# A change to a kernel

A Trainium2 kernel in Tile for eight cores. Each change is traced through the code before it is run; then its result is given, and at the end why.

## The inputs

From the reference program:

~~~python
kernel_name = 'mk_prb_d1_jaxref_r8_76b629'
~~~

The reference program's inputs, by name, type and shape, before any split over the cores:

~~~text
L0_attn_x: bfloat16 [16, 256, 128]
L0_attn_Wq: bfloat16 [128, 128]
L0_attn_bq: bfloat16 [128]
L0_attn_Wk: bfloat16 [128, 128]
L0_attn_bk: bfloat16 [128]
L0_attn_Wv: bfloat16 [128, 128]
L0_attn_bv: bfloat16 [128]
L0_attn_Wo: bfloat16 [128, 128]
L0_attn_bo: bfloat16 [128]
L0_attn_rel_emb: bfloat16 [32, 16]
L0_ffn_router_weight: bfloat16 [8, 128]
L0_ffn_router_bias: bfloat16 [8]
L0_ffn_gate_up_proj: bfloat16 [8, 512, 128]
L0_ffn_gate_up_proj_bias: bfloat16 [8, 512]
L0_ffn_down_proj: bfloat16 [8, 128, 256]
L0_ffn_down_proj_bias: bfloat16 [8, 128]
~~~

## The kernel

This version passes the check below.

~~~python
import math
import ml_dtypes
import numpy as np
import concourse.bass as bass
from concourse import mybir
from concourse.dve_ops import TENSOR_ADD_SAT
from concourse.libnrt import (
    TRN2_NUM_CORES_PER_NODE,
    PhysicalAddress,
    get_dma_mask_from_physical,
    logical_to_physical_core_id,
)
ACT = mybir.ActivationFunctionType
ALU = mybir.AluOpType
AX = mybir.AxisListType
F32 = mybir.dt.float32
BF = mybir.dt.bfloat16
H, HD, D, N, T = 16, 8, 128, 256, 512
E, I = 8, 256
SCALE = HD ** -0.5
ALPHA, LIMIT = 1.702, 7.0
SILU_CAP = ALPHA * LIMIT / (1.0 + math.exp(-ALPHA * LIMIT))
NEG = -1e30
EPS = 1e-5
LIFT = 75.0
NCORES = 8
NODE = TRN2_NUM_CORES_PER_NODE
def input_shard_spec():
    return {"L0_attn_x": (("core_a", "core_b", "hbm"), None, None)}
def _one_hot():
    n = np.arange(N)
    large = 16 + (
        np.log(np.maximum(n, 1).astype(np.float32) / 16) / math.log(128 / 16) * 16
    ).astype(np.int32)
    bucket = np.where(n < 16, n, np.minimum(large, 31))
    table = np.zeros((32, 384), np.float32)
    table[bucket, n + 127] = 1.0
    return table.astype(ml_dtypes.bfloat16)
def _constants():
    c = np.zeros((128, 524), np.float32)
    c[:, 0:128] = np.eye(128)
    c[:, 128:256] = np.eye(128)[:, ::-1]
    for r in range(128):
        h = r // 8
        c[r, 256 + 128 * (h // 8) + 64 + h % 8] = -1.0
    for r in range(64):
        c[r, 512 + r // 8] = 1.0
    for i in range(8):
        c[64 + i, 512 + i] = 1.0
        c[64 + i, 522:524] = 1.0
    return c.astype(ml_dtypes.bfloat16)
def _arms(arm):
    rank = arm.logical % NCORES
    base = arm.logical - rank
    phys = [
        logical_to_physical_core_id(base + r, arm.node_id_4, trn_type="TRN2")
        for r in range(NCORES)
    ]
    masks = [0] + [get_dma_mask_from_physical(phys[r], phys[0]) for r in range(1, NCORES)]
    return rank, phys, masks
def kernel(tc, ins, outs):
    nc = tc.nc
    x = ins["L0_attn_x"]
    xf = x[:, :, :].flatten_outer_dims()
    out = outs[0]
    gu = ins["L0_ffn_gate_up_proj"][:, :, :].flatten_outer_dims()
    dn = ins["L0_ffn_down_proj"][:, :, :].flatten_outer_dims()
    const_d = nc.inline_tensor(_constants(), name="constants")
    onehot_d = nc.inline_tensor(_one_hot(), name="rel_onehot")
    tz = nc.dram_tensor("rel_rows", [H, 384], BF)
    cd = nc.dram_tensor("combine_rows", [E, T], BF)
    with (
        tc.sbuf_pool(name="sb", bufs=1) as sb,
        tc.sbuf_pool(name="work", bufs=3) as wk,
        tc.psum_pool(name="psS", bufs=2) as psS,
        tc.psum_pool(name="psF", bufs=2) as psF,
        tc.psum_pool(name="psO", bufs=1) as psO,
        tc.psum_pool(name="psY", bufs=1) as psY,
        tc.manual_schedule(engines={mybir.EngineType.Activation, mybir.EngineType.Pool}),
    ):
        st = sb.tile([64, 128], BF, name="st")
        nc.vector.memset(st[:], 0.0)
        xt = sb.tile([128, 4, 128], BF, name="xt")
        nc.sync.dma_start(out=xt[:], in_=xf.rearrange("(p t) d -> p t d", t=4))
        con = sb.tile([128, 524], BF, name="con")
        nc.scalar.dma_start(out=con[:], in_=const_d[:, :])
        eps = sb.tile([128, 1], F32, name="eps")
        nc.vector.memset(eps[:], EPS)
        warm = sb.tile([128, 1], F32, name="warm")
        nc.scalar.activation(warm[:], eps[:], ACT.Sqrt)
        rel = sb.tile([32, H], BF, name="rel")
        nc.gpsimd.dma_start(out=rel[:], in_=ins["L0_attn_rel_emb"][:, :])
        oneh = sb.tile([32, 384], BF, name="oneh")
        nc.gpsimd.dma_start(out=oneh[:], in_=onehot_d[:, :])
        for i, b in enumerate(("bq", "bk")):
            nc.scalar.dma_start(out=st[41 + i:42 + i, :], in_=ins["L0_attn_" + b][:].rearrange("(o d) -> o d", o=1))
        wst = sb.tile([128, 4, 128], BF, name="wst")
        for i, w in enumerate(("Wq", "Wk", "Wv", "Wo")):
            (nc.sync if i < 2 else nc.scalar).dma_start(out=wst[:, i, :], in_=ins["L0_attn_" + w][:, :])
        nc.gpsimd.dma_start(
            out=st[0:32, :],
            in_=ins["L0_ffn_gate_up_proj_bias"][:, :].rearrange("e (t p) -> (e t) p", p=128),
        )
        nc.gpsimd.dma_start(out=st[32:40, :], in_=ins["L0_ffn_router_weight"][:, :])
        nc.gpsimd.dma_start(out=st[40:41, :], in_=ins["L0_attn_bv"][:].rearrange("(o d) -> o d", o=1))
        guT = sb.tile([128, E * 2 * I], BF, name="guT")
        for i in range(4):
            nc.sync.dma_start_transpose(
                out=guT[:, i * 1024:(i + 1) * 1024], in_=gu[i * 1024:(i + 1) * 1024, :]
            )
        dnT = sb.tile([128, 2, E * 128], BF, name="dnT")
        nc.sync.dma_start_transpose(out=dnT[:], in_=dn)
        ident, flip = con[:, 0:128], con[:, 128:256]
        ones = sb.tile([1, 128], BF, name="ones")
        nc.vector.memset(ones[:], 1.0)
        zero = sb.tile([128, 1], BF, name="zero")
        nc.vector.memset(zero[:], 0.0)
        wp = sb.tile([128, 2, 2, 128], BF, name="wp")
        nc.vector.memset(wp[:], 0.0)
        va = sb.tile([128, 4, H, HD + 1], BF, name="va")
        nc.vector.memset(va[:, :, :, HD], 1.0)
        tsb = sb.tile([H, 384], BF, name="tsb")
        nc.vector.memset(tsb[:, 0:127], NEG)
        stats = sb.tile([128, 4, 6], F32, name="stats")
        mv = sb.tile([128, 4, 2], F32, name="mv")
        for t in range(4):
            nc.vector.bn_stats(stats[:, t, :], xt[:, t, :])
        for t in range(4):
            nc.vector.bn_aggr(mv[:, t, :], stats[:, t, :])
        rstd = sb.tile([128, 4], F32, name="rstd")
        nc.scalar.activation(rstd[:], mv[:, :, 1], ACT.Sqrt, bias=eps[:])
        nc.scalar.activation(warm[:], eps[:], ACT.Exp)
        nc.vector.reciprocal(rstd[:], rstd[:])
        xn = sb.tile([128, 4, 128], BF, name="xn")
        for t in range(4):
            nc.vector.tensor_scalar(
                xn[:, t, :], xt[:, t, :], mv[:, t, 0:1], rstd[:, t:t + 1], op0=ALU.subtract, op1=ALU.mult
            )
        pt = psF.tile([H, 384], F32, name="pt", tag="F")
        nc.tensor.matmul(pt[:], lhsT=rel[:], rhs=oneh[:], start=True, stop=True)
        tmx = sb.tile([H, 1], F32, name="tmx")
        nc.vector.tensor_reduce(tmx[:], pt[:, 127:383], axis=AX.X, op=ALU.max)
        nc.vector.tensor_scalar(tsb[:, 127:384], pt[:, 127:384], tmx[:], SCALE, op0=ALU.subtract, op1=ALU.mult)
        nc.gpsimd.dma_start(out=tz[:, :], in_=tsb[:])
        bt = sb.tile([128, H, 256], BF, name="bt")
        for m in range(4):
            src = bass.AP(tensor=tz, offset=4 * 384 * m, ap=[[1, 128], [384, 4], [1, 256]])
            nc.gpsimd.dma_start(out=bt[:, 4 * m:4 * m + 4, :], in_=src)
        rb = sb.tile([128, E], BF, name="rb")
        nc.gpsimd.dma_start(
            out=rb[:], in_=ins["L0_ffn_router_bias"][:].rearrange("(o e) -> o e", o=1).broadcast_to([128, E])
        )
        db = sb.tile([E, 128], BF, name="db")
        nc.gpsimd.dma_start(out=db[:], in_=ins["L0_ffn_down_proj_bias"][:, :])
        bo = sb.tile([1, 128], BF, name="bo")
        nc.gpsimd.dma_start(out=bo[:], in_=ins["L0_attn_bo"][:].rearrange("(o d) -> o d", o=1))
        xnT = sb.tile([128, T], BF, name="xnT")
        px = psF.tile([128, T], BF, name="px", tag="F")
        for t in range(4):
            nc.tensor.transpose(px[:, t * 128:(t + 1) * 128], xn[:, t, :], ident)
        nc.vector.tensor_copy(
            xnT[:].rearrange("d (p t) -> d t p", t=4), px[:].rearrange("d (t p) -> d t p", t=4)
        )
        wT = sb.tile([128, 4, 128], BF, name="wT")
        pw = psF.tile([128, 4, 128], BF, name="pw", tag="F")
        for i in range(4):
            nc.tensor.transpose(pw[:, i, :], wst[:, i, :], ident)
        nc.scalar.copy(wT[:], pw[:])
        nc.vector.tensor_copy(wp[:, :, :, 0:64], pw[:, 0:2, :].rearrange("p w (a c) -> p w a c", a=2))
        pst = psF.tile([128, 2, 64], BF, name="pst", tag="F")
        nc.tensor.transpose(pst[:, 0, :], st[:], con[0:64, 0:64])
        nc.tensor.transpose(pst[0:64, 1, :], st[:, 64:128], con[0:64, 0:64])
        cols = sb.tile([128, 43], F32, name="cols")
        nc.vector.tensor_copy(cols[:], pst[:, 0, 0:43])
        mask = sb.tile([128, 12], F32, name="mask")
        nc.vector.tensor_copy(mask[:], con[:, 512:524])
        nc.vector.tensor_copy(mask[0:64, 8:12:2], pst[0:64, 0, 41:43])
        nc.vector.tensor_copy(mask[0:64, 9:12:2], pst[0:64, 1, 41:43])
        colb = sb.tile([128, 9], BF, name="colb")
        nc.vector.tensor_copy(colb[:], pst[:, 0, 32:41])
        gb = sb.tile([128, 32], F32, name="gb")
        nc.vector.tensor_scalar(gb[:], cols[:, 0:32], ALPHA, None, op0=ALU.mult)
        ub = sb.tile([128, 32], F32, name="ub")
        nc.vector.tensor_scalar(ub[:], cols[:, 0:32], 1.0, None, op0=ALU.add)
        qk = sb.tile([128, 2, T], BF, name="qk")
        qT = sb.tile([128, 2, T], BF, name="qT")
        kT = sb.tile([128, 2, T], BF, name="kT")
        km = sb.tile([128, 8, 2, T], BF, name="km")
        pqk = psS.tile([128, 2, 512], F32, name="pqk", tag="S")
        for w in (1, 0):
            nc.tensor.matmul(pqk[:, w, :], lhsT=wT[:, w, :], rhs=xnT[:], start=True, stop=True)
        for w in (1, 0):
            nc.scalar.activation(qk[:, w, :], pqk[:, w, :], ACT.Identity, bias=cols[:, 41 + w:42 + w])
        kx = sb.tile([128, 2, T], BF, name="kx")
        pk = sb.tile([128, 2, T], BF, name="pk")
        top1 = sb.tile([128, T], BF, name="top1")
        def bound(b):
            c = slice(b * N, (b + 1) * N)
            for j, (op, init) in enumerate(((ALU.max, NEG), (ALU.min, -NEG))):
                nc.vector.tensor_tensor_scan(
                    kx[:, j, c], zero[:].broadcast_to([128, N]), qk[:, 1, c], init, op0=ALU.add, op1=op
                )
            nc.vector.tensor_tensor(pk[:, :, c], kx[:, :, c], qk[:, 0:1, c].broadcast_to([128, 2, N]), op=ALU.mult)
            nc.vector.tensor_tensor(top1[:, c], pk[:, 0, c], pk[:, 1, c], op=ALU.max)
        def shift(b):
            c = slice(b * N, (b + 1) * N)
            psh = psF.tile([128, 2, N], F32, name="psh", tag="F")
            for a in range(2):
                nc.tensor.matmul(
                    psh[:, a, :], lhsT=con[:, 256 + 128 * a:384 + 128 * a], rhs=top1[:, c], start=True, stop=True
                )
            nc.scalar.activation(qT[64:72, :, c], psh[64:72], ACT.Copy, bias=LIFT)
        def one_head(eng, i, a, b):
            c = slice(b * N, (b + 1) * N)
            if eng is nc.vector:
                eng.tensor_scalar(km[:, i, a, c], kT[:, a, c], mask[:, i:i + 1], None, op0=ALU.mult)
            else:
                eng.tensor_tensor(km[:, i, a, c], kT[:, a, c], mask[:, i:i + 1].broadcast_to([128, N]), op=ALU.mult)
        def project(a):
            pq = psS.tile([128, 2, 512], F32, name="pq", tag="S")
            nc.tensor.matmul(pq[:, 1, :], lhsT=wp[:, 1, a, :], rhs=xnT[:], start=True, stop=True)
            nc.tensor.matmul(pq[:, 0, :], lhsT=wp[:, 0, a, :], rhs=xnT[:], start=True, stop=True)
            nc.scalar.activation(kT[:, a, :], pq[:, 1, :], ACT.Identity, bias=mask[:, 10 + a:11 + a])
            nc.scalar.activation(qT[:, a, :], pq[:, 0, :], ACT.Identity, bias=mask[:, 8 + a:9 + a])
        bound(0)
        project(0)
        project(1)
        shift(0)
        for i in range(8):
            one_head(nc.vector, i, 0, 0)
        for b in range(2):
            for i in range(8):
                one_head(nc.gpsimd, i, 1, b)
        pv = psF.tile([128, 4, 128], F32, name="pv", tag="F")
        for t in range(4):
            nc.tensor.matmul(pv[:, t, :], lhsT=xnT[:, t * 128:(t + 1) * 128], rhs=wT[:, 2, :], start=True, stop=True)
        nc.vector.tensor_copy(
            va[:, :, :, 0:HD], pv[:].rearrange("p t (h e) -> p t h e", h=H)
        )
        u1 = sb.tile([128, 16, T], BF, name="u1")
        sg = sb.tile([128, 16, T], BF, name="sg")
        ups = [(e, i) for e in range(E) for i in range(2)]
        def up(step):
            e, i = ups[step]
            pu = psF.tile([128, T], F32, name="pu", tag="F")
            col = e * 2 * I + I + i * 128
            nc.tensor.matmul(pu[:], lhsT=guT[:, col:col + 128], rhs=xnT[:], start=True, stop=True)
            jc = e * 4 + 2 + i
            nc.vector.custom_op(
                TENSOR_ADD_SAT, out=u1[:, step, :], in0=pu[:],
                in1=ub[:, jc:jc + 1].broadcast_to([128, T]), s0=LIMIT + 1.0, s1=1.0 - LIMIT,
            )
        def weigh(step):
            nc.gpsimd.tensor_tensor(u1[:, step, :], u1[:, step, :], cb[:, ups[step][0], :], op=ALU.mult)
        def gate(step, pg):
            e, i = ups[step]
            col = e * 2 * I + i * 128
            nc.tensor.matmul(pg, lhsT=guT[:, col:col + 128], rhs=xnT[:], start=True, stop=True)
            jc = e * 4 + i
            nc.scalar.activation(sg[:, step, :], pg, ACT.Silu, bias=gb[:, jc:jc + 1], scale=ALPHA)
        def down(step):
            e, i = ups[step]
            nc.vector.tensor_scalar(sg[:, step, :], sg[:, step, :], SILU_CAP, None, op0=ALU.min)
            ac = wk.tile([128, T], BF, name="ac", tag="ac")
            nc.vector.tensor_tensor(ac[:], sg[:, step, :], u1[:, step, :], op=ALU.mult)
            for t in range(4):
                nc.tensor.matmul(
                    y[:, t, :], lhsT=ac[:, t:T:4], rhs=dnT[:, i, e * 128:(e + 1) * 128],
                    start=False, stop=(step == 15 and t == 3),
                )
        pr = psF.tile([128, 4, E], F32, name="pr", tag="F")
        for t in range(4):
            nc.tensor.matmul(pr[:, t, :], lhsT=xnT[:, t * 128:(t + 1) * 128], rhs=colb[:, 0:8], start=True, stop=True)
        lg = sb.tile([128, 4, E], F32, name="lg")
        nc.vector.tensor_tensor(lg[:], pr[:], rb[:].unsqueeze(1).broadcast_to([128, 4, E]), op=ALU.add)
        top = sb.tile([128, 4, 8], F32, name="top")
        for t in range(4):
            nc.vector.max(top[:, t, :], lg[:, t, :])
        sel = sb.tile([128, 4, E], F32, name="sel")
        nc.vector.tensor_tensor(sel[:], lg[:], top[:, :, 3:4].broadcast_to([128, 4, E]), op=ALU.is_ge)
        le = sb.tile([128, 4, E], F32, name="le")
        nc.vector.tensor_tensor(le[:], lg[:], top[:, :, 0:1].broadcast_to([128, 4, E]), op=ALU.subtract)
        ee = sb.tile([128, 4, E], F32, name="ee")
        nc.scalar.activation(ee[:], le[:], ACT.Exp)
        nc.vector.tensor_tensor(ee[:], ee[:], sel[:], op=ALU.mult)
        es = sb.tile([128, 4], F32, name="es")
        nc.vector.reduce_sum(es[:], ee[:], axis=AX.X)
        nc.vector.reciprocal(es[:], es[:])
        cmb = sb.tile([128, 4, E], BF, name="cmb")
        nc.vector.tensor_tensor(cmb[:], ee[:], es[:].unsqueeze(2).broadcast_to([128, 4, E]), op=ALU.mult)
        pc = psF.tile([E, T], BF, name="pc", tag="F")
        for t in range(4):
            nc.tensor.transpose(pc[:, t * 128:(t + 1) * 128], cmb[:, t, :], ident)
        cT = sb.tile([E, T], BF, name="cT")
        nc.vector.tensor_copy(cT[:], pc[:])
        cS = sb.tile([E, T], BF, name="cS")
        nc.vector.tensor_scalar(cS[:], cT[:], 1.0 / ALPHA, None, op0=ALU.mult)
        nc.sync.dma_start(out=cd[:, :], in_=cS[:])
        cb = sb.tile([128, E, T], BF, name="cb")
        for j in range(2):
            nc.sync.dma_start(
                out=cb[:, 4 * j:4 * j + 4, :],
                in_=bass.AP(tensor=cd, offset=4 * j * T, ap=[[0, 128], [T, 4], [1, T]]),
            )
        bound(1)
        shift(1)
        for i in range(8):
            one_head(nc.vector, i, 0, 1)
        pb = psF.tile([1, 128], F32, name="pb", tag="F")
        nc.tensor.matmul(pb[:], lhsT=colb[:, 8:9], rhs=wT[:, 3, :], start=True, stop=True)
        brow = sb.tile([1, 128], BF, name="brow")
        nc.vector.tensor_tensor(brow[:], pb[:], bo[:], op=ALU.add)
        y = psY.tile([128, 4, 128], F32, name="y")
        for t in range(4):
            nc.tensor.matmul(y[:, t, :], lhsT=cT[:, t:T:4], rhs=db[:], start=(t == 0), stop=False)
        for t in range(4):
            nc.tensor.matmul(y[:, t, :], lhsT=ones[:], rhs=brow[:], start=False, stop=False)
        oT = sb.tile([128, T], BF, name="oT")
        step = 0
        for b in range(2):
            q0 = b * N
            o = psO.tile([128, 2, H, HD + 1], F32, name="o", tag="O")
            for hp in range(8):
                s = psS.tile([128, 2, 512], F32, name="s", tag="S")
                for j in range(2):
                    h = 2 * hp + j
                    a, i = h // 8, h % 8
                    nc.tensor.matmul(s[:, j, 0:256], lhsT=flip, rhs=bt[:, h, :], start=True, stop=False)
                    nc.tensor.matmul(s[:, j, 256:384], lhsT=flip, rhs=bt[:, h, 0:128], start=False, stop=False)
                for j in range(2):
                    h = 2 * hp + j
                    a, i = h // 8, h % 8
                    nc.tensor.matmul(
                        s[:, j, 0:256], lhsT=km[:, i, a, q0:q0 + 128], rhs=qT[:, a, q0:q0 + N], start=False, stop=False
                    )
                    nc.tensor.matmul(
                        s[:, j, 256:384], lhsT=km[:, i, a, q0 + 128:q0 + N], rhs=qT[:, a, q0 + 128:q0 + N],
                        start=False, stop=True,
                    )
                p = wk.tile([128, 2, 384], BF, name="p", tag="P")
                nc.scalar.activation(p[:], s[:, :, 0:384], ACT.Exp)
                up(step)
                weigh(step)
                step += 1
                for j in range(2):
                    h = 2 * hp + j
                    v0, v1 = va[:, 2 * b, h, :], va[:, 2 * b + 1, h, :]
                    nc.tensor.matmul(o[:, 0, h, :], lhsT=p[:, j, 0:128], rhs=v0, start=True, stop=True)
                    nc.tensor.matmul(o[:, 1, h, :], lhsT=p[:, j, 128:256], rhs=v0, start=True, stop=False)
                    nc.tensor.matmul(o[:, 1, h, :], lhsT=p[:, j, 256:384], rhs=v1, start=False, stop=True)
            rl = wk.tile([128, 2, H], F32, name="rl", tag="rl")
            nc.vector.reciprocal(rl[:], o[:, :, :, HD])
            on = wk.tile([128, 2, H, HD], BF, name="on", tag="on")
            nc.vector.tensor_tensor(
                on[:], o[:, :, :, 0:HD], rl[:].unsqueeze(3).broadcast_to([128, 2, H, HD]), op=ALU.mult
            )
            po = psF.tile([128, N], BF, name="po", tag="F")
            for t in range(2):
                nc.tensor.transpose(po[:, t * 128:(t + 1) * 128], on[:, t, :, :].rearrange("p h e -> p (h e)"), ident)
            nc.vector.tensor_copy(oT[:, q0:q0 + N], po[:])
        for t in range(4):
            nc.tensor.matmul(y[:, t, :], lhsT=oT[:, t:T:4], rhs=wT[:, 3, :], start=False, stop=False)
        for step in range(16):
            if step % 2 == 0:
                pg = psS.tile([128, 2, 512], F32, name="pg2", tag="S")
                for k in range(2):
                    gate(step + k, pg[:, k, :])
            down(step)
        every = sb.tile([128, NCORES, 4, 128], BF, name="every")
        mine = sb.tile([128, 4, 128], BF, name="mine")
        nc.gpsimd.memset(every[:], 0.0)
        nc.vector.tensor_tensor(mine[:], y[:], xt[:], op=ALU.add)
        with tc.collective(replica_groups=[list(range(NCORES))], shared_outs=[every[:]], sems=1) as cc:
            (recv,) = cc.sems
            for arm in tc.SwitchCoreId([mybir.EngineType.Pool], n=4 * NODE):
                rank, phys, masks = _arms(arm)
                if rank:
                    to = PhysicalAddress.from_phys(phys[0])
                    cc.remote_dma(
                        every[:, rank], mine[:], remote_sem=recv, pid=to.pnc, routing_id=to.rid,
                        dma_engine_mask=masks[rank],
                    )
                else:
                    cc.wait_entry_barrier(synchronizes=[every[:]])
                    cc.wait_inc(recv, sum(bin(k).count("1") for k in masks), acquire=[every[:]])
        of = out[:, :, :].flatten_outer_dims().rearrange("(r p t) d -> p r t d", p=128, t=4)
        nc.scalar.dma_start(out=of[:, 0], in_=mine[:])
        nc.sync.dma_start(out=of[:, 1:NCORES], in_=every[:, 1:NCORES])
~~~

## The check

Each version is built for the chip and then run in the instruction-level simulator with its race detector on. The run must end, and the outputs must be finite and agree with the reference within bounds. A version can fail by a data race, a semaphore race, a deadlock, NaN or inf, wrong values, a read of memory that it has not written, or a refusal by the build. The simulator fills memory that was never written with NaN and refuses most reads of bytes that still belong to an earlier tile. Tile gives a tile its slot at its first write; tiles of one tag take their slots in the order in which the code first writes them, while other ready work may be reordered; a deadlock over slots is found when the kernel is built.

## Change 1, to the kernel above

~~~diff
--- before.py
+++ after.py
@@ -60,6 +60,9 @@
     return rank, phys, masks
 def kernel(tc, ins, outs):
     nc = tc.nc
+    pe, act, dve, pool = (
+        mybir.EngineType.PE, mybir.EngineType.Activation, mybir.EngineType.DVE, mybir.EngineType.Pool,
+    )
     x = ins["L0_attn_x"]
     xf = x[:, :, :].flatten_outer_dims()
     out = outs[0]
@@ -69,6 +72,8 @@
     onehot_d = nc.inline_tensor(_one_hot(), name="rel_onehot")
     tz = nc.dram_tensor("rel_rows", [H, 384], BF)
     cd = nc.dram_tensor("combine_rows", [E, T], BF)
+    def row(ap):
+        return ap[:].rearrange("(o d) -> o d", o=1)
     with (
         tc.sbuf_pool(name="sb", bufs=1) as sb,
         tc.sbuf_pool(name="work", bufs=3) as wk,
@@ -76,33 +81,37 @@
         tc.psum_pool(name="psF", bufs=2) as psF,
         tc.psum_pool(name="psO", bufs=1) as psO,
         tc.psum_pool(name="psY", bufs=1) as psY,
-        tc.manual_schedule(engines={mybir.EngineType.Activation, mybir.EngineType.Pool}),
+        tc.manual_schedule(engines={pe, act, dve, pool}),
     ):
         st = sb.tile([64, 128], BF, name="st")
         nc.vector.memset(st[:], 0.0)
+        eps = sb.tile([128, 1], F32, name="eps")
+        nc.vector.memset(eps[:], EPS)
         xt = sb.tile([128, 4, 128], BF, name="xt")
         nc.sync.dma_start(out=xt[:], in_=xf.rearrange("(p t) d -> p t d", t=4))
         con = sb.tile([128, 524], BF, name="con")
         nc.scalar.dma_start(out=con[:], in_=const_d[:, :])
-        eps = sb.tile([128, 1], F32, name="eps")
-        nc.vector.memset(eps[:], EPS)
-        warm = sb.tile([128, 1], F32, name="warm")
-        nc.scalar.activation(warm[:], eps[:], ACT.Sqrt)
         rel = sb.tile([32, H], BF, name="rel")
         nc.gpsimd.dma_start(out=rel[:], in_=ins["L0_attn_rel_emb"][:, :])
         oneh = sb.tile([32, 384], BF, name="oneh")
         nc.gpsimd.dma_start(out=oneh[:], in_=onehot_d[:, :])
-        for i, b in enumerate(("bq", "bk")):
-            nc.scalar.dma_start(out=st[41 + i:42 + i, :], in_=ins["L0_attn_" + b][:].rearrange("(o d) -> o d", o=1))
         wst = sb.tile([128, 4, 128], BF, name="wst")
-        for i, w in enumerate(("Wq", "Wk", "Wv", "Wo")):
-            (nc.sync if i < 2 else nc.scalar).dma_start(out=wst[:, i, :], in_=ins["L0_attn_" + w][:, :])
+        nc.sync.dma_start(out=wst[:, 0, :], in_=ins["L0_attn_Wq"][:, :])
+        nc.sync.dma_start(out=wst[:, 1, :], in_=ins["L0_attn_Wk"][:, :])
+        nc.scalar.dma_start(out=st[41:42, :], in_=row(ins["L0_attn_bq"]))
+        nc.scalar.dma_start(out=st[42:43, :], in_=row(ins["L0_attn_bk"]))
+        warm = sb.tile([128, 1], F32, name="warm")
+        nc.scalar.activation(warm[:], eps[:], ACT.Sqrt)
+        nc.scalar.dma_start(out=wst[:, 2, :], in_=ins["L0_attn_Wv"][:, :])
         nc.gpsimd.dma_start(
             out=st[0:32, :],
             in_=ins["L0_ffn_gate_up_proj_bias"][:, :].rearrange("e (t p) -> (e t) p", p=128),
         )
         nc.gpsimd.dma_start(out=st[32:40, :], in_=ins["L0_ffn_router_weight"][:, :])
-        nc.gpsimd.dma_start(out=st[40:41, :], in_=ins["L0_attn_bv"][:].rearrange("(o d) -> o d", o=1))
+        nc.gpsimd.dma_start(out=st[40:41, :], in_=row(ins["L0_attn_bv"]))
+        rb = sb.tile([128, E], BF, name="rb")
+        nc.gpsimd.dma_start(out=rb[:], in_=row(ins["L0_ffn_router_bias"]).broadcast_to([128, E]))
+        nc.sync.dma_start(out=wst[:, 3, :], in_=ins["L0_attn_Wo"][:, :])
         guT = sb.tile([128, E * 2 * I], BF, name="guT")
         for i in range(4):
             nc.sync.dma_start_transpose(
@@ -129,45 +138,46 @@
             nc.vector.bn_aggr(mv[:, t, :], stats[:, t, :])
         rstd = sb.tile([128, 4], F32, name="rstd")
         nc.scalar.activation(rstd[:], mv[:, :, 1], ACT.Sqrt, bias=eps[:])
-        nc.scalar.activation(warm[:], eps[:], ACT.Exp)
-        nc.vector.reciprocal(rstd[:], rstd[:])
-        xn = sb.tile([128, 4, 128], BF, name="xn")
-        for t in range(4):
-            nc.vector.tensor_scalar(
-                xn[:, t, :], xt[:, t, :], mv[:, t, 0:1], rstd[:, t:t + 1], op0=ALU.subtract, op1=ALU.mult
-            )
         pt = psF.tile([H, 384], F32, name="pt", tag="F")
         nc.tensor.matmul(pt[:], lhsT=rel[:], rhs=oneh[:], start=True, stop=True)
-        tmx = sb.tile([H, 1], F32, name="tmx")
-        nc.vector.tensor_reduce(tmx[:], pt[:, 127:383], axis=AX.X, op=ALU.max)
-        nc.vector.tensor_scalar(tsb[:, 127:384], pt[:, 127:384], tmx[:], SCALE, op0=ALU.subtract, op1=ALU.mult)
+        tmx = sb.tile([H, 2], F32, name="tmx")
+        nc.vector.tensor_reduce(tmx[:, 0:1], pt[:, 127:383], axis=AX.X, op=ALU.max)
+        nc.vector.tensor_scalar(tmx[:, 1:2], tmx[:, 0:1], -SCALE, None, op0=ALU.mult)
+        nc.scalar.activation(tsb[:, 127:384], pt[:, 127:384], ACT.Identity, bias=tmx[:, 1:2], scale=SCALE)
+        nc.scalar.activation(warm[:], eps[:], ACT.Exp)
         nc.gpsimd.dma_start(out=tz[:, :], in_=tsb[:])
         bt = sb.tile([128, H, 256], BF, name="bt")
-        for m in range(4):
-            src = bass.AP(tensor=tz, offset=4 * 384 * m, ap=[[1, 128], [384, 4], [1, 256]])
-            nc.gpsimd.dma_start(out=bt[:, 4 * m:4 * m + 4, :], in_=src)
-        rb = sb.tile([128, E], BF, name="rb")
-        nc.gpsimd.dma_start(
-            out=rb[:], in_=ins["L0_ffn_router_bias"][:].rearrange("(o e) -> o e", o=1).broadcast_to([128, E])
-        )
+        for h0, h1 in ((0, 2), (2, 8), (8, 16)):
+            src = bass.AP(tensor=tz, offset=384 * h0, ap=[[1, 128], [384, h1 - h0], [1, 256]])
+            nc.gpsimd.dma_start(out=bt[:, h0:h1, :], in_=src)
         db = sb.tile([E, 128], BF, name="db")
         nc.gpsimd.dma_start(out=db[:], in_=ins["L0_ffn_down_proj_bias"][:, :])
         bo = sb.tile([1, 128], BF, name="bo")
-        nc.gpsimd.dma_start(out=bo[:], in_=ins["L0_attn_bo"][:].rearrange("(o d) -> o d", o=1))
+        nc.gpsimd.dma_start(out=bo[:], in_=row(ins["L0_attn_bo"]))
+        nc.vector.reciprocal(rstd[:], rstd[:])
+        xn = sb.tile([128, 4, 128], BF, name="xn")
+        for t in range(4):
+            nc.vector.tensor_scalar(
+                xn[:, t, :], xt[:, t, :], mv[:, t, 0:1], rstd[:, t:t + 1], op0=ALU.subtract, op1=ALU.mult
+            )
+        wT = sb.tile([128, 4, 128], BF, name="wT")
+        pre = psS.tile([128, 2, 1024], BF, name="pre", tag="S")
+        pw = pre[:, 0, 0:512].rearrange("p (w c) -> p w c", w=4)
+        pst = pre[:, 1, 0:128].rearrange("p (w c) -> p w c", w=2)
+        for w in range(2):
+            nc.tensor.transpose(pw[:, w, :], wst[:, w, :], ident)
+        nc.vector.tensor_copy(wT[:, 0:2, :], pw[:, 0:2, :])
+        nc.vector.tensor_copy(wp[:, :, :, 0:64], pw[:, 0:2, :].rearrange("p w (a c) -> p w a c", a=2))
         xnT = sb.tile([128, T], BF, name="xnT")
         px = psF.tile([128, T], BF, name="px", tag="F")
         for t in range(4):
             nc.tensor.transpose(px[:, t * 128:(t + 1) * 128], xn[:, t, :], ident)
-        nc.vector.tensor_copy(
-            xnT[:].rearrange("d (p t) -> d t p", t=4), px[:].rearrange("d (t p) -> d t p", t=4)
-        )
-        wT = sb.tile([128, 4, 128], BF, name="wT")
-        pw = psF.tile([128, 4, 128], BF, name="pw", tag="F")
-        for i in range(4):
-            nc.tensor.transpose(pw[:, i, :], wst[:, i, :], ident)
-        nc.scalar.copy(wT[:], pw[:])
-        nc.vector.tensor_copy(wp[:, :, :, 0:64], pw[:, 0:2, :].rearrange("p w (a c) -> p w a c", a=2))
-        pst = psF.tile([128, 2, 64], BF, name="pst", tag="F")
+        def tokens(b):
+            nc.vector.tensor_copy(
+                xnT[:, b * N:(b + 1) * N].rearrange("d (p t) -> d t p", t=4),
+                px[:].rearrange("d (t p) -> d t p", t=4)[:, :, 64 * b:64 * b + 64],
+            )
+        tokens(0)
         nc.tensor.transpose(pst[:, 0, :], st[:], con[0:64, 0:64])
         nc.tensor.transpose(pst[0:64, 1, :], st[:, 64:128], con[0:64, 0:64])
         cols = sb.tile([128, 43], F32, name="cols")
@@ -178,67 +188,155 @@
         nc.vector.tensor_copy(mask[0:64, 9:12:2], pst[0:64, 1, 41:43])
         colb = sb.tile([128, 9], BF, name="colb")
         nc.vector.tensor_copy(colb[:], pst[:, 0, 32:41])
-        gb = sb.tile([128, 32], F32, name="gb")
-        nc.vector.tensor_scalar(gb[:], cols[:, 0:32], ALPHA, None, op0=ALU.mult)
-        ub = sb.tile([128, 32], F32, name="ub")
-        nc.vector.tensor_scalar(ub[:], cols[:, 0:32], 1.0, None, op0=ALU.add)
+        for w in range(2, 4):
+            nc.tensor.transpose(pw[:, w, :], wst[:, w, :], ident)
+        tokens(1)
+        nc.vector.tensor_copy(wT[:, 2:4, :], pw[:, 2:4, :])
         qk = sb.tile([128, 2, T], BF, name="qk")
         qT = sb.tile([128, 2, T], BF, name="qT")
         kT = sb.tile([128, 2, T], BF, name="kT")
         km = sb.tile([128, 8, 2, T], BF, name="km")
+        half = [slice(0, N), slice(N, T)]
         pqk = psS.tile([128, 2, 512], F32, name="pqk", tag="S")
-        for w in (1, 0):
-            nc.tensor.matmul(pqk[:, w, :], lhsT=wT[:, w, :], rhs=xnT[:], start=True, stop=True)
-        for w in (1, 0):
-            nc.scalar.activation(qk[:, w, :], pqk[:, w, :], ACT.Identity, bias=cols[:, 41 + w:42 + w])
+        def packed(b):
+            for w in (1, 0):
+                nc.tensor.matmul(pqk[:, w, half[b]], lhsT=wT[:, w, :], rhs=xnT[:, half[b]], start=True, stop=True)
+        def packed_out(b):
+            for w in (1, 0):
+                nc.scalar.activation(
+                    qk[:, w, half[b]], pqk[:, w, half[b]], ACT.Identity, bias=cols[:, 41 + w:42 + w]
+                )
+        def project(w, a, dst):
+            nc.tensor.matmul(dst, lhsT=wp[:, w, a, :], rhs=xnT[:], start=True, stop=True)
+        def project_out(w, a, src):
+            nc.scalar.activation(
+                (qT, kT)[w][:, a, :], src, ACT.Identity, bias=mask[:, 8 + 2 * w + a:9 + 2 * w + a]
+            )
+        packed(0)
+        packed_out(0)
+        pq0 = psS.tile([128, 2, 512], F32, name="pq0", tag="S")
+        project(1, 0, pq0[:, 1, :])
+        project_out(1, 0, pq0[:, 1, :])
+        packed(1)
+        packed_out(1)
+        project(0, 0, pq0[:, 0, :])
+        project_out(0, 0, pq0[:, 0, :])
+        pr = psF.tile([128, 4, E], F32, name="pr", tag="F")
+        for t in range(4):
+            nc.tensor.matmul(pr[:, t, :], lhsT=xnT[:, t * 128:(t + 1) * 128], rhs=colb[:, 0:8], start=True, stop=True)
+        lg = sb.tile([128, 4, E], F32, name="lg")
+        top = sb.tile([128, 4, 8], F32, name="top")
+        sel = sb.tile([128, 4, E], F32, name="sel")
+        le = sb.tile([128, 4, E], F32, name="le")
+        ee = sb.tile([128, 4, E], F32, name="ee")
+        es = sb.tile([128, 4], F32, name="es")
+        cmb = sb.tile([128, 4, E], BF, name="cmb")
         kx = sb.tile([128, 2, T], BF, name="kx")
         pk = sb.tile([128, 2, T], BF, name="pk")
         top1 = sb.tile([128, T], BF, name="top1")
-        def bound(b):
-            c = slice(b * N, (b + 1) * N)
-            for j, (op, init) in enumerate(((ALU.max, NEG), (ALU.min, -NEG))):
-                nc.vector.tensor_tensor_scan(
-                    kx[:, j, c], zero[:].broadcast_to([128, N]), qk[:, 1, c], init, op0=ALU.add, op1=op
-                )
+        def scan(j, b):
+            op, init = ((ALU.max, NEG), (ALU.min, -NEG))[j]
+            nc.vector.tensor_tensor_scan(
+                kx[:, j, half[b]], zero[:].broadcast_to([128, N]), qk[:, 1, half[b]], init, op0=ALU.add, op1=op
+            )
+        def ends(b):
+            c = half[b]
             nc.vector.tensor_tensor(pk[:, :, c], kx[:, :, c], qk[:, 0:1, c].broadcast_to([128, 2, N]), op=ALU.mult)
+        def larger(b):
+            c = half[b]
             nc.vector.tensor_tensor(top1[:, c], pk[:, 0, c], pk[:, 1, c], op=ALU.max)
         def shift(b):
-            c = slice(b * N, (b + 1) * N)
             psh = psF.tile([128, 2, N], F32, name="psh", tag="F")
             for a in range(2):
                 nc.tensor.matmul(
-                    psh[:, a, :], lhsT=con[:, 256 + 128 * a:384 + 128 * a], rhs=top1[:, c], start=True, stop=True
-                )
-            nc.scalar.activation(qT[64:72, :, c], psh[64:72], ACT.Copy, bias=LIFT)
+                    psh[:, a, :], lhsT=con[:, 256 + 128 * a:384 + 128 * a], rhs=top1[:, half[b]], start=True, stop=True
+                )
+            nc.scalar.activation(qT[64:72, :, half[b]], psh[64:72], ACT.Copy, bias=LIFT)
         def one_head(eng, i, a, b):
-            c = slice(b * N, (b + 1) * N)
+            c = half[b]
             if eng is nc.vector:
                 eng.tensor_scalar(km[:, i, a, c], kT[:, a, c], mask[:, i:i + 1], None, op0=ALU.mult)
             else:
                 eng.tensor_tensor(km[:, i, a, c], kT[:, a, c], mask[:, i:i + 1].broadcast_to([128, N]), op=ALU.mult)
-        def project(a):
-            pq = psS.tile([128, 2, 512], F32, name="pq", tag="S")
-            nc.tensor.matmul(pq[:, 1, :], lhsT=wp[:, 1, a, :], rhs=xnT[:], start=True, stop=True)
-            nc.tensor.matmul(pq[:, 0, :], lhsT=wp[:, 0, a, :], rhs=xnT[:], start=True, stop=True)
-            nc.scalar.activation(kT[:, a, :], pq[:, 1, :], ACT.Identity, bias=mask[:, 10 + a:11 + a])
-            nc.scalar.activation(qT[:, a, :], pq[:, 0, :], ACT.Identity, bias=mask[:, 8 + a:9 + a])
-        bound(0)
-        project(0)
-        project(1)
+        scan(0, 0)
+        nc.vector.tensor_tensor(lg[:], pr[:], rb[:].unsqueeze(1).broadcast_to([128, 4, E]), op=ALU.add)
+        scan(1, 0)
+        one_head(nc.vector, 0, 0, 0)
+        ends(0)
+        one_head(nc.vector, 1, 0, 0)
+        larger(0)
+        for t in range(4):
+            nc.vector.max(top[:, t, :], lg[:, t, :])
+        nc.vector.tensor_tensor(le[:], lg[:], top[:, :, 0:1].broadcast_to([128, 4, E]), op=ALU.subtract)
         shift(0)
+        pq1 = [
+            psY.tile([128, 512], F32, name="pq1q", tag="Y"),
+            psO.tile([128, 512], F32, name="pq1k", tag="O"),
+        ]
+        project(1, 1, pq1[1][:])
+        project_out(1, 1, pq1[1][:])
+        project(0, 1, pq1[0][:])
+        nc.scalar.activation(ee[:], le[:], ACT.Exp)
+        nc.vector.tensor_tensor(sel[:], lg[:], top[:, :, 3:4].broadcast_to([128, 4, E]), op=ALU.is_ge)
+        pv = psF.tile([128, 4, 128], F32, name="pv", tag="F")
+        for t in range(4):
+            nc.tensor.matmul(pv[:, t, :], lhsT=xnT[:, t * 128:(t + 1) * 128], rhs=wT[:, 2, :], start=True, stop=True)
+        def scores(step):
+            b, hp = step // 8, step % 8
+            q0 = b * N
+            s = psS.tile([128, 2, 512], F32, name="s", tag="S")
+            for j in range(2):
+                h = 2 * hp + j
+                nc.tensor.matmul(s[:, j, 0:256], lhsT=flip, rhs=bt[:, h, :], start=True, stop=False)
+                nc.tensor.matmul(s[:, j, 256:384], lhsT=flip, rhs=bt[:, h, 0:128], start=False, stop=False)
+            for j in range(2):
+                h = 2 * hp + j
+                a, i = h // 8, h % 8
+                nc.tensor.matmul(
+                    s[:, j, 0:256], lhsT=km[:, i, a, q0:q0 + 128], rhs=qT[:, a, q0:q0 + N], start=False, stop=False
+                )
+                nc.tensor.matmul(
+                    s[:, j, 256:384], lhsT=km[:, i, a, q0 + 128:q0 + N], rhs=qT[:, a, q0 + 128:q0 + N],
+                    start=False, stop=True,
+                )
+            return s
+        ss = [scores(0)]
+        for i in range(2, 4):
+            one_head(nc.vector, i, 0, 0)
+        nc.vector.tensor_copy(va[:, :, :, 0:HD], pv[:].rearrange("p t (h e) -> p t h e", h=H))
+        nc.vector.tensor_tensor(ee[:], ee[:], sel[:], op=ALU.mult)
+        nc.vector.reduce_sum(es[:], ee[:], axis=AX.X)
+        nc.vector.reciprocal(es[:], es[:])
+        nc.vector.tensor_tensor(cmb[:], ee[:], es[:].unsqueeze(2).broadcast_to([128, 4, E]), op=ALU.mult)
+        ss.append(scores(1))
         for i in range(8):
+            one_head(nc.gpsimd, i, 1, 0)
+        for i in range(4, 6):
             one_head(nc.vector, i, 0, 0)
-        for b in range(2):
-            for i in range(8):
-                one_head(nc.gpsimd, i, 1, b)
-        pv = psF.tile([128, 4, 128], F32, name="pv", tag="F")
-        for t in range(4):
-            nc.tensor.matmul(pv[:, t, :], lhsT=xnT[:, t * 128:(t + 1) * 128], rhs=wT[:, 2, :], start=True, stop=True)
-        nc.vector.tensor_copy(
-            va[:, :, :, 0:HD], pv[:].rearrange("p t (h e) -> p t h e", h=H)
-        )
+        pc = psF.tile([E, T], BF, name="pc", tag="F")
+        for t in range(4):
+            nc.tensor.transpose(pc[:, t * 128:(t + 1) * 128], cmb[:, t, :], ident)
+        cS = sb.tile([E, T], BF, name="cS")
+        nc.vector.tensor_scalar(cS[:], pc[:], 1.0 / ALPHA, None, op0=ALU.mult)
+        nc.sync.dma_start(out=cd[:, :], in_=cS[:])
+        cb = sb.tile([128, E, T], BF, name="cb")
+        for j in range(2):
+            nc.sync.dma_start(
+                out=cb[:, 4 * j:4 * j + 4, :],
+                in_=bass.AP(tensor=cd, offset=4 * j * T, ap=[[0, 128], [T, 4], [1, T]]),
+            )
+        cT = sb.tile([E, T], BF, name="cT")
+        nc.vector.tensor_copy(cT[:], pc[:])
+        for i in range(6, 8):
+            one_head(nc.vector, i, 0, 0)
+        for i in range(8):
+            one_head(nc.gpsimd, i, 1, 1)
         u1 = sb.tile([128, 16, T], BF, name="u1")
         sg = sb.tile([128, 16, T], BF, name="sg")
+        gb = sb.tile([128, 32], F32, name="gb")
+        ub = sb.tile([128, 32], F32, name="ub")
+        nc.vector.tensor_scalar(ub[:], cols[:, 0:32], 1.0, None, op0=ALU.add)
+        nc.vector.tensor_scalar(gb[:], cols[:, 0:32], ALPHA, None, op0=ALU.mult)
         ups = [(e, i) for e in range(E) for i in range(2)]
         def up(step):
             e, i = ups[step]
@@ -250,14 +348,80 @@
                 TENSOR_ADD_SAT, out=u1[:, step, :], in0=pu[:],
                 in1=ub[:, jc:jc + 1].broadcast_to([128, T]), s0=LIMIT + 1.0, s1=1.0 - LIMIT,
             )
-        def weigh(step):
             nc.gpsimd.tensor_tensor(u1[:, step, :], u1[:, step, :], cb[:, ups[step][0], :], op=ALU.mult)
-        def gate(step, pg):
-            e, i = ups[step]
-            col = e * 2 * I + i * 128
-            nc.tensor.matmul(pg, lhsT=guT[:, col:col + 128], rhs=xnT[:], start=True, stop=True)
-            jc = e * 4 + i
-            nc.scalar.activation(sg[:, step, :], pg, ACT.Silu, bias=gb[:, jc:jc + 1], scale=ALPHA)
+        oT = sb.tile([128, T], BF, name="oT")
+        ll = sb.tile([128, 2, 2, H], F32, name="ll")
+        y = None
+        for step in range(16):
+            b, hp = step // 8, step % 8
+            p = wk.tile([128, 2, 384], BF, name="p", tag="P")
+            nc.scalar.activation(p[:], ss[step][:, :, 0:384], ACT.Exp)
+            if step == 0:
+                project_out(0, 1, pq1[0][:])
+            if hp == 0:
+                o = psO.tile([128, 2, H, HD + 1], F32, name="o", tag="O")
+            if step >= 2:
+                up(step - 2)
+            for j in range(2):
+                h = 2 * hp + j
+                v0, v1 = va[:, 2 * b, h, :], va[:, 2 * b + 1, h, :]
+                nc.tensor.matmul(o[:, 0, h, :], lhsT=p[:, j, 0:128], rhs=v0, start=True, stop=True)
+                nc.tensor.matmul(o[:, 1, h, :], lhsT=p[:, j, 128:256], rhs=v0, start=True, stop=False)
+                nc.tensor.matmul(o[:, 1, h, :], lhsT=p[:, j, 256:384], rhs=v1, start=False, stop=True)
+            if step + 2 < 16:
+                ss.append(scores(step + 2))
+            if step == 0:
+                scan(0, 1)
+                scan(1, 1)
+            if step == 1:
+                ends(1)
+                larger(1)
+                pb = psF.tile([1, 128], F32, name="pb", tag="F")
+                nc.tensor.matmul(pb[:], lhsT=colb[:, 8:9], rhs=wT[:, 3, :], start=True, stop=True)
+                brow = sb.tile([1, 128], BF, name="brow")
+                nc.vector.tensor_tensor(brow[:], pb[:], bo[:], op=ALU.add)
+            if step == 2:
+                y = psY.tile([128, 4, 128], F32, name="y", tag="Y")
+                nc.tensor.matmul(
+                    y[:].rearrange("p t d -> p (t d)"), lhsT=ident, rhs=xt[:].rearrange("p t d -> p (t d)"),
+                    start=True, stop=False,
+                )
+                for t in range(4):
+                    nc.tensor.matmul(y[:, t, :], lhsT=cT[:, t:T:4], rhs=db[:], start=False, stop=False)
+                for t in range(4):
+                    nc.tensor.matmul(y[:, t, :], lhsT=ones[:], rhs=brow[:], start=False, stop=False)
+            if step == 3:
+                shift(1)
+            if 2 <= step < 6:
+                for i in range(2 * step - 4, 2 * step - 2):
+                    one_head(nc.vector, i, 0, 1)
+            if hp == 7:
+                nc.vector.tensor_scalar(ll[:, b], o[:, :, :, HD], 1e-30, None, op0=ALU.max)
+                rl = wk.tile([128, 2, H], F32, name="rl", tag="rl")
+                nc.vector.reciprocal(rl[:], ll[:, b])
+                on = wk.tile([128, 2, H, HD], BF, name="on", tag="on")
+                nc.vector.tensor_tensor(
+                    on[:], o[:, :, :, 0:HD], rl[:].unsqueeze(3).broadcast_to([128, 2, H, HD]), op=ALU.mult
+                )
+                if b == 1:
+                    up(14)
+                    up(15)
+                po = psF.tile([128, N], BF, name="po", tag="F")
+                for t in range(2):
+                    nc.tensor.transpose(po[:, t * 128:(t + 1) * 128], on[:, t, :, :].rearrange("p h e -> p (h e)"), ident)
+                nc.vector.tensor_copy(oT[:, half[b]], po[:])
+        def gates(pair):
+            pg = psS.tile([128, 2, 512], F32, name="pg", tag="S")
+            for k in range(2):
+                e, i = ups[2 * pair + k]
+                col = e * 2 * I + i * 128
+                nc.tensor.matmul(pg[:, k, :], lhsT=guT[:, col:col + 128], rhs=xnT[:], start=True, stop=True)
+            for k in range(2):
+                e, i = ups[2 * pair + k]
+                jc = e * 4 + i
+                nc.scalar.activation(
+                    sg[:, 2 * pair + k, :], pg[:, k, :], ACT.Silu, bias=gb[:, jc:jc + 1], scale=ALPHA
+                )
         def down(step):
             e, i = ups[step]
             nc.vector.tensor_scalar(sg[:, step, :], sg[:, step, :], SILU_CAP, None, op0=ALU.min)
@@ -268,108 +432,20 @@
                     y[:, t, :], lhsT=ac[:, t:T:4], rhs=dnT[:, i, e * 128:(e + 1) * 128],
                     start=False, stop=(step == 15 and t == 3),
                 )
-        pr = psF.tile([128, 4, E], F32, name="pr", tag="F")
-        for t in range(4):
-            nc.tensor.matmul(pr[:, t, :], lhsT=xnT[:, t * 128:(t + 1) * 128], rhs=colb[:, 0:8], start=True, stop=True)
-        lg = sb.tile([128, 4, E], F32, name="lg")
-        nc.vector.tensor_tensor(lg[:], pr[:], rb[:].unsqueeze(1).broadcast_to([128, 4, E]), op=ALU.add)
-        top = sb.tile([128, 4, 8], F32, name="top")
-        for t in range(4):
-            nc.vector.max(top[:, t, :], lg[:, t, :])
-        sel = sb.tile([128, 4, E], F32, name="sel")
-        nc.vector.tensor_tensor(sel[:], lg[:], top[:, :, 3:4].broadcast_to([128, 4, E]), op=ALU.is_ge)
-        le = sb.tile([128, 4, E], F32, name="le")
-        nc.vector.tensor_tensor(le[:], lg[:], top[:, :, 0:1].broadcast_to([128, 4, E]), op=ALU.subtract)
-        ee = sb.tile([128, 4, E], F32, name="ee")
-        nc.scalar.activation(ee[:], le[:], ACT.Exp)
-        nc.vector.tensor_tensor(ee[:], ee[:], sel[:], op=ALU.mult)
-        es = sb.tile([128, 4], F32, name="es")
-        nc.vector.reduce_sum(es[:], ee[:], axis=AX.X)
-        nc.vector.reciprocal(es[:], es[:])
-        cmb = sb.tile([128, 4, E], BF, name="cmb")
-        nc.vector.tensor_tensor(cmb[:], ee[:], es[:].unsqueeze(2).broadcast_to([128, 4, E]), op=ALU.mult)
-        pc = psF.tile([E, T], BF, name="pc", tag="F")
-        for t in range(4):
-            nc.tensor.transpose(pc[:, t * 128:(t + 1) * 128], cmb[:, t, :], ident)
-        cT = sb.tile([E, T], BF, name="cT")
-        nc.vector.tensor_copy(cT[:], pc[:])
-        cS = sb.tile([E, T], BF, name="cS")
-        nc.vector.tensor_scalar(cS[:], cT[:], 1.0 / ALPHA, None, op0=ALU.mult)
-        nc.sync.dma_start(out=cd[:, :], in_=cS[:])
-        cb = sb.tile([128, E, T], BF, name="cb")
-        for j in range(2):
-            nc.sync.dma_start(
-                out=cb[:, 4 * j:4 * j + 4, :],
-                in_=bass.AP(tensor=cd, offset=4 * j * T, ap=[[0, 128], [T, 4], [1, T]]),
-            )
-        bound(1)
-        shift(1)
-        for i in range(8):
-            one_head(nc.vector, i, 0, 1)
-        pb = psF.tile([1, 128], F32, name="pb", tag="F")
-        nc.tensor.matmul(pb[:], lhsT=colb[:, 8:9], rhs=wT[:, 3, :], start=True, stop=True)
-        brow = sb.tile([1, 128], BF, name="brow")
-        nc.vector.tensor_tensor(brow[:], pb[:], bo[:], op=ALU.add)
-        y = psY.tile([128, 4, 128], F32, name="y")
-        for t in range(4):
-            nc.tensor.matmul(y[:, t, :], lhsT=cT[:, t:T:4], rhs=db[:], start=(t == 0), stop=False)
-        for t in range(4):
-            nc.tensor.matmul(y[:, t, :], lhsT=ones[:], rhs=brow[:], start=False, stop=False)
-        oT = sb.tile([128, T], BF, name="oT")
-        step = 0
-        for b in range(2):
-            q0 = b * N
-            o = psO.tile([128, 2, H, HD + 1], F32, name="o", tag="O")
-            for hp in range(8):
-                s = psS.tile([128, 2, 512], F32, name="s", tag="S")
-                for j in range(2):
-                    h = 2 * hp + j
-                    a, i = h // 8, h % 8
-                    nc.tensor.matmul(s[:, j, 0:256], lhsT=flip, rhs=bt[:, h, :], start=True, stop=False)
-                    nc.tensor.matmul(s[:, j, 256:384], lhsT=flip, rhs=bt[:, h, 0:128], start=False, stop=False)
-                for j in range(2):
-                    h = 2 * hp + j
-                    a, i = h // 8, h % 8
-                    nc.tensor.matmul(
-                        s[:, j, 0:256], lhsT=km[:, i, a, q0:q0 + 128], rhs=qT[:, a, q0:q0 + N], start=False, stop=False
-                    )
-                    nc.tensor.matmul(
-                        s[:, j, 256:384], lhsT=km[:, i, a, q0 + 128:q0 + N], rhs=qT[:, a, q0 + 128:q0 + N],
-                        start=False, stop=True,
-                    )
-                p = wk.tile([128, 2, 384], BF, name="p", tag="P")
-                nc.scalar.activation(p[:], s[:, :, 0:384], ACT.Exp)
-                up(step)
-                weigh(step)
-                step += 1
-                for j in range(2):
-                    h = 2 * hp + j
-                    v0, v1 = va[:, 2 * b, h, :], va[:, 2 * b + 1, h, :]
-                    nc.tensor.matmul(o[:, 0, h, :], lhsT=p[:, j, 0:128], rhs=v0, start=True, stop=True)
-                    nc.tensor.matmul(o[:, 1, h, :], lhsT=p[:, j, 128:256], rhs=v0, start=True, stop=False)
-                    nc.tensor.matmul(o[:, 1, h, :], lhsT=p[:, j, 256:384], rhs=v1, start=False, stop=True)
-            rl = wk.tile([128, 2, H], F32, name="rl", tag="rl")
-            nc.vector.reciprocal(rl[:], o[:, :, :, HD])
-            on = wk.tile([128, 2, H, HD], BF, name="on", tag="on")
-            nc.vector.tensor_tensor(
-                on[:], o[:, :, :, 0:HD], rl[:].unsqueeze(3).broadcast_to([128, 2, H, HD]), op=ALU.mult
-            )
-            po = psF.tile([128, N], BF, name="po", tag="F")
-            for t in range(2):
-                nc.tensor.transpose(po[:, t * 128:(t + 1) * 128], on[:, t, :, :].rearrange("p h e -> p (h e)"), ident)
-            nc.vector.tensor_copy(oT[:, q0:q0 + N], po[:])
+        gates(0)
+        gates(1)
         for t in range(4):
             nc.tensor.matmul(y[:, t, :], lhsT=oT[:, t:T:4], rhs=wT[:, 3, :], start=False, stop=False)
-        for step in range(16):
-            if step % 2 == 0:
-                pg = psS.tile([128, 2, 512], F32, name="pg2", tag="S")
-                for k in range(2):
-                    gate(step + k, pg[:, k, :])
-            down(step)
+        for pair in range(8):
+            if pair + 2 < 8:
+                gates(pair + 2)
+            down(2 * pair)
+            down(2 * pair + 1)
         every = sb.tile([128, NCORES, 4, 128], BF, name="every")
         mine = sb.tile([128, 4, 128], BF, name="mine")
         nc.gpsimd.memset(every[:], 0.0)
-        nc.vector.tensor_tensor(mine[:], y[:], xt[:], op=ALU.add)
+        nc.vector.tensor_copy(mine[:, 0:2], y[:, 0:2])
+        nc.scalar.copy(mine[:, 2:4], y[:, 2:4])
         with tc.collective(replica_groups=[list(range(NCORES))], shared_outs=[every[:]], sems=1) as cc:
             (recv,) = cc.sems
             for arm in tc.SwitchCoreId([mybir.EngineType.Pool], n=4 * NODE):
~~~

### Trace

1. Hunks in the diff's order.
- `pe, act, dve, pool` and `manual_schedule(engines={pe, act, dve, pool})`: TensorE and VectorE now also run in written order. `row` is a helper.
- Loads: `eps` and `warm` move, Wo goes to sync, `rb` loads earlier.
- `tsb` is written by ScalarE, with `tmx` two columns wide. `bt` loads in three head ranges.
- `pw` and `pst` become views of `pre` (tag S, two banks). `xnT` is filled in halves by `tokens`.
- `packed`, `project` and their `_out` halves are split. `pq1` takes one bank from tag Y and one from tag O.
- Router math, `shift(0)`, `scores`, `cS`/`cb`/`cT` and `up` are reordered.
- The main loop is pipelined two steps ahead, `ll` clamps at 1e-30, and `y` gets `xt` through an identity matmul.
- `gates` is pipelined by pairs. `mine` is copied half by VectorE, half by ScalarE.

2. PSUM space: S is 2 × 4 KiB (four banks; `pre` is 2·1024·2 = 4096 B, which fits), F two banks, O one, Y one. The sum is eight of eight. `pq1q` and `pq1k` are 512·4 = 2048 B each, one bank.

3. Does `tsb` keep its value? Before: (pt − max)·SCALE. Now: pt·SCALE + (−SCALE·max), from `tmx[:, 1:2]`. Equal. Columns 0:127 still come from the memset. `bt` ranges (0,2), (2,8), (8,16) cover sixteen heads at offset 384·h0; the largest column read is 127 + 255 = 382 < 384.

4. `tokens(b)`: the destination index is p·4 + t over 64 p values, and the source is `px` with p from 64b to 64b+63. Both calls together fill all 512 columns. TensorE writes `pw[:, 2:4]` in the bank VectorE reads for `pw[:, 0:2]`; both views are of one tile, so Tile's bank tracking orders them.

5. S slots: `pre` 0, `pqk` 1, `pq0` 0, s0 1, s1 0. `pq0` needs `pre` done; its last reader `wT[:, 2:4]` precedes in VectorE order and needs only earlier transposes. s0 needs `packed_out(1)` and s1 needs `project_out(0, 0, ...)`, both earlier on ScalarE. s2 is written in step 0 after the Exp of s0. Step 13 writes s15, and `gates(0)` and `gates(1)` follow the Exps of steps 14 and 15. No cycle.

6. F slots run pt, px, pr, psh, pv, pc, pb, pu0, and so on. `pv` needs `pr` read by the `lg` add, which stands earlier on VectorE; `pc` needs `psh` read by the `shift(0)` ACTIVATE. `pc` itself waits for `cmb`, which needs `ee` from ScalarE, issued before the first `p`. In step 1 `pb` is followed at once by its reader `brow`. `o` waits for `pq1k`, read by `project_out(1, 1, ...)`; `y` in step 2 waits for `pq1q`, read in step 0. No deadlock is visible.

7. `km` before use: scores(0) uses i = 0, 1; scores(1) i = 2, 3; scores(2) and (3) i = 4..7, all written above the loop. Scores(4..7) use a = 1 from Pool. Scores(8), traced in step 6, follows the one_heads of steps 2 to 5, which write all eight of half 1, and `shift(1)` in step 3. All are written first.

8. Who writes `qT`, and in which order? `shift(0)` runs `nc.scalar.activation(qT[64:72, :, half[b]], ...)`: rows 64..71, both a values, columns 0:256. In the old code both `project` calls stood before it. Now `project_out(0, 1, pq1[0][:])` runs in the loop under `if step == 0:`, after `shift(0)`. Its destination is `(qT, kT)[w][:, a, :]`: all 128 partitions of `qT[:, 1, :]`, all 512 columns. ScalarE follows written order, and Tile also orders the two overlapping writes. The later write wins, so `qT[64:72, 1, 0:256]` is replaced. No race.

9. What replaces it? `wp` is zero beyond column 63, so rows 64..127 of the projection are 0. The bias is `mask[:, 9:10]`; `con` sets only columns 522:524 at rows 64..71, which are mask columns 10 and 11, so the bias there is 0. The replaced rows become exactly 0. `kT` rows 64..71 are 1, and `km` picks row 64+i for head i. So the term LIFT minus the per-query bound is missing for heads 8..15 of batch 0, steps 4 to 7. For a = 0 the projection came before `shift(0)`, and half 1 is repaired by `shift(1)`, so the loss stops there.

10. Does the loss matter? Softmax cancels a per-row shift, so the ratio is right as long as exp neither overflows nor underflows. Without the shift, `p` is exp(q·k + relative bias), with no factor SCALE on q·k. A score above about 88.7 gives inf in `p`. Then `o` is inf, the max with 1e-30 leaves inf, the reciprocal is 0, and inf·0 is NaN in `on`. Very negative rows give sum 0, and the 1e-30 clamp turns them into zeros, which is a finite wrong value. If all scores are moderate, nothing is seen. The inputs' scale is not printed. The evidence that it is large: the code spends scans, products and a matmul on a bound and lifts by 75, close to the fp32 exp limit, which is needless for scores of a few units.

11. Remaining places. `y`: one `start=True` identity matmul over the full bank, then only `start=False`; the Trainium skill's page on PSUM says the first clears the bank's bits and the rest accumulate, so the residual adds correctly. The final removal of `+ xt` matches. `mine` halves are read from one bank by two engines; Tile serializes such a same-bank pair of two engines in one tile. In `gates`, the two k halves lie in separate banks. `up` now includes the Pool multiply by `cb`, whose DMA precedes it; `up(14)` and `up(15)` come before `down`.

12. Weighing: no cycle, race, unwritten read or illegal operand was found. The one fault, certain on every schedule, is the overwritten shift of `qT[64:72, 1, 0:256]`. Its visible effect depends on score size; with scores that need the bound, Exp overflows at steps 4 to 7 and NaN follows in `on`. The forecast is inf or NaN, with underflow to wrong values second and a harmless pass if scores stay small.

Verdict before the run: it produces NaN or inf (chance of passing: 27 in 100).

### Result

The version produced NaN or inf.

~~~text
concourse.bass_interp.WorkerFailure: Worker process crashed during simulation: 1 (exit code 1), 3 (exit code 1), 4 (exit code 1), 6 (exit code 1)
Worker 1 raised bass_rust.NonfiniteError: dt.float32@s_401_set:[[1024, 128], [512, 2], [1, 384]]_acted has 76 nonfinite elements, 0.07731119791666666%
(The other workers' errors are in this exception's `raised`, and on stderr.)
~~~

## Trying a fix

Steps 8 to 10 found this fault. The message's `[[1024, 128], [512, 2], [1, 384]]` is the Exp's view of `s`: 76 of 128·2·384 = 98304 outputs are nonfinite, 0.0773%. The repair must project `qT[:, 1, :]` before `shift(0)` writes its rows.

~~~diff
--- before.py
+++ after.py
@@ -269,5 +269,4 @@
             nc.vector.max(top[:, t, :], lg[:, t, :])
         nc.vector.tensor_tensor(le[:], lg[:], top[:, :, 0:1].broadcast_to([128, 4, E]), op=ALU.subtract)
-        shift(0)
         pq1 = [
             psY.tile([128, 512], F32, name="pq1q", tag="Y"),
@@ -277,4 +276,6 @@
         project_out(1, 1, pq1[1][:])
         project(0, 1, pq1[0][:])
+        project_out(0, 1, pq1[0][:])
+        shift(0)
         nc.scalar.activation(ee[:], le[:], ACT.Exp)
         nc.vector.tensor_tensor(sel[:], lg[:], top[:, :, 3:4].broadcast_to([128, 4, E]), op=ALU.is_ge)
@@ -357,6 +358,4 @@
             p = wk.tile([128, 2, 384], BF, name="p", tag="P")
             nc.scalar.activation(p[:], ss[step][:, :, 0:384], ACT.Exp)
-            if step == 0:
-                project_out(0, 1, pq1[0][:])
             if hp == 0:
                 o = psO.tile([128, 2, H, HD + 1], F32, name="o", tag="O")
~~~

Both projections of `qT` now precede `shift(0)`, and `scores(0)` follows it, so heads 8 to 15 of batch 0 regain their bound. Tag F keeps the order pr, psh, pv; tags Y and O are read sooner, and no space is added. Every input of the moved work is issued earlier, so no cycle arises. A second numeric fault hidden by the inf is the remaining, small risk. Chance of passing: 90 in 100.

The patched version passed the check.

The pass (not run on a chip) confirms that the order cures the fault; the three edits were tested only together. It gives up the deferral of `project_out(0, 1, pq1[0][:])`: `shift(0)`, the router's Exp and the first score Exp now wait behind it. "The repair must project" is too strong: evacuating the `a = 1` half of `psh` after that call, still before `scores(4)`, should also do (not tried). No other place needs mending.

## Why change 1 failed

The deciding rule comes from the code: of two overlapping writes on ScalarE the later one wins, and Exp can overflow on scores that lack their bound. The first kernel has the same full-height write, but it was protected because `project(1)` is called before `shift(0)`. The tile reported is likely one of steps 4 to 7; the message does not name the step.

On a chip the same ScalarE program order and arithmetic would overflow `p` and spoil those heads; this is a real fault, not a checker objection (not run).

The trace in hindsight. The forecast was right. Step 8 decided it, with step 9 confining the loss to heads 8 to 15 of batch 0. Step 9's words that `con` sets only columns 522:524 at rows 64..71 hold only among the bias columns 520:524: `c[64 + i, 512 + i] = 1.0` also sets the head mask there. The zero bias in `mask[:, 9:10]` is unaffected. Step 10 rested on a guess, since the input scale is not printed: it inferred large scores from the bound and from `LIFT`. The result settles that doubt, since some scores did overflow Exp. The check stopped at Exp's output, before the NaN in `on` that the step foresaw. The patched version passed, so the run showed no second fault.

To carry over. When a reorder moves a write past another write to the same tile, check whether their ranges overlap and which value the later readers need. Here the evacuation of a matmul covered all rows and replaced the values that guard an Exp from overflow.
